# A change to a kernel

A Trainium2 kernel in raw Bass. Each change is traced through the code before it is run; then its result is given, and at the end why.

## The inputs

From the reference program:

~~~python
kernel_name = 'mk_seq_preln_d1_jaxref_r8_f2696e'
_drawn_inputs = setup_inputs
def setup_inputs(seed: int=0):
    np.random.seed(seed)
    _w = jnp.asarray
    def _L0_attn_setup():
        import jax, jax.numpy as jnp
        import numpy as np
        NUM_HEADS = 16
        HIDDEN = 128
        HEAD = HIDDEN // NUM_HEADS
        key = jax.random.key(seed)
        k1, k2 = jax.random.split(key)
        embeddings = jax.random.normal(k1, (4, 256, HIDDEN), dtype=jnp.float32)
        w_qkv = jax.random.normal(k2, (HIDDEN, 3 * HIDDEN), dtype=jnp.float32) * (1.0 / np.sqrt(HIDDEN))
        return {'embeddings': embeddings, 'w_qkv': w_qkv}
    _L0_attn_in = _L0_attn_setup()
    def _L0_ffn_setup():
        import jax, jax.numpy as jnp
        import numpy as np
        EPS = 1e-09
        key = jax.random.key(seed)
        k1, k2, k3, k4 = jax.random.split(key, 4)
        B, T, H, D, E = (2, 256, 128, 128, 8)
        x = jax.random.normal(k1, (B, T, H), dtype=jnp.float32)
        gate_w = jax.random.normal(k2, (E, H), dtype=jnp.float32) * 0.02
        gate_up_proj = jax.random.normal(k3, (E, H, 2 * D), dtype=jnp.float32) * 0.02
        down_proj = jax.random.normal(k4, (E, D, H), dtype=jnp.float32) * 0.02
        return {'x': x, 'gate_w': gate_w, 'gate_up_proj': gate_up_proj, 'down_proj': down_proj}
    _L0_ffn_in = _L0_ffn_setup()
    _d = {'L0_attn_embeddings': _L0_attn_in['embeddings'], 'L0_attn_w_qkv': _L0_attn_in['w_qkv'], 'L0_ffn_gate_w': _L0_ffn_in['gate_w'], 'L0_ffn_gate_up_proj': _L0_ffn_in['gate_up_proj'], 'L0_ffn_down_proj': _L0_ffn_in['down_proj']}
    _x0 = _d['L0_attn_embeddings']
    _d['L0_attn_embeddings'] = jax.random.normal(jax.random.fold_in(jax.random.key(seed), 1), (16, 512, 128), dtype=_x0.dtype)
    del _x0
    return _d
def setup_inputs(seed=0):
    import zlib
    import numpy as np
    out = dict(_drawn_inputs(seed))
    spreads = {}
    factors = {'L0_ffn_gate_w': 8.0, 'L0_ffn_gate_up_proj': 8.0, 'L0_ffn_down_proj': 8.0}
    for name, (base, spread) in spreads.items():
        noise = np.random.default_rng([zlib.crc32(name.encode()), seed]).standard_normal(out[name].shape)
        drawn = base * np.exp(spread * noise) if base else spread * noise
        out[name] = jnp.asarray(drawn.astype(out[name].dtype))
    for name, factor in factors.items():
        out[name] = (out[name] * factor).astype(out[name].dtype)
    return out
~~~

## The kernel

This version passes the check below. Parts that the changes do not touch are left out, as marked.

~~~python
import concourse.bass as bass
from concourse import mybir
from contextlib import ExitStack
FP32 = mybir.dt.float32
BF16 = mybir.dt.bfloat16
FP32R = mybir.dt.float32r
ALU = mybir.AluOpType
ACT = mybir.ActivationFunctionType
AX = mybir.AxisListType
class Step:
    def __init__(self, number, passes, unroll, least, most, batches):
        self.number, self.passes, self.unroll = number, passes, unroll
        self.least, self.most, self.batches = least, most, batches
        self.slot = least % unroll
    def buffer(self, ahead):
        return (self.least + ahead) % self.unroll
    def loads(self, ahead):
        return self.passes * 16 + 16 * ((self.least + ahead) // self.unroll + 1)
    def has(self, ahead):
        first, last = self.least + ahead, self.most + ahead
        assert (0 <= first and last < self.batches) or first == last or last < 0 or first >= self.batches
        return 0 <= first and last < self.batches
    def count(self, per_batch, ahead, k):
        least = per_batch * (self.least + ahead) + k
        if self.least == self.most:
            return max(least, 0)
        assert least > 0
        return self.number * per_batch + (per_batch * ahead + k)
def walk(engine, before, unroll, loops, after, batches):
    for s in before:
        yield Step(s, 0, unroll, s, s, batches)
    first = before[-1] + 1
    with engine.Fori(0, loops) as i:
        for k in range(first, first + unroll):
            yield Step(i * unroll + k, i, unroll, k, k + (loops - 1) * unroll, batches)
    for s in after:
        yield Step(s, 0, unroll, s, s, batches)
# ... lines 38 to 46 left out
):
    B, S, H = x.shape
    E = gate_w.shape[1]
    NH = 16
    D = H // NH
    NT = S // 128
    LN_EPS = 1e-5
    TOP_EPS = 1e-9
    SCALE = float(H) ** -0.5
    Q_PARTS = (0, 0, 0, 1, 1, 2)
    K_PARTS = (0, 1, 2, 0, 1, 0)
    PARTS = 3
    MAX_ROW = 96
    GH = 4
    NG = NH // GH
    UNITS = NG * NT
    HALF = NH // 2
    TILES = NH * NT
    BANKS = 3
    def bank_free(tile):
        if tile >= BANKS:
            return tile - BANKS + 1
        before = [n for n in range(TILES) if n % BANKS == tile]
        return before[-1] + 1 - TILES
    MAX_TILES = [5] * 12 + [4] + [0] * 3
    assert sum(MAX_TILES) == TILES
    AT_CTX, AT_XT, AT_Q, AT_K, AT_V, AT_MAX = 3, 4, 6, 8, 10, 14
    x_v = x.rearrange("b (t p) h -> b p t h", p=128)
    out_v = out.rearrange("b (t p) h -> b p t h", p=128)
    q_scratch = nc.dram_tensor("q_scratch", (2, PARTS, NH, D, S), BF16, kind="Internal").ap()
    k_scratch = nc.dram_tensor("k_scratch", (2, PARTS, NH, D, S), BF16, kind="Internal").ap()
    max_scratch = nc.dram_tensor("max_scratch", (2, PARTS, NH, S), BF16, kind="Internal").ap()
    route_scratch = nc.dram_tensor("route_scratch", (3, E, NT, 128), FP32, kind="Internal").ap()
    with ExitStack() as whole:
        def sem(name, stack=whole):
            return stack.enter_context(nc.semaphore(name))
        def sb(name, shape, dtype, stack=whole):
            return stack.enter_context(nc.sbuf_tensor(name, shape, dtype))
        def ps(name, shape, dtype, stack=whole):
            return stack.enter_context(nc.psum_tensor(name, shape, dtype))
        stood = sem("stood")
        x_all = sb("x_all", [128, B * S], FP32)
        ident = sb("ident", [128, 128], FP32)
# ... lines 90 to 99 left out
        with ExitStack() as one:
            w_sb = sb("w_sb", [128, 3 * H], FP32, one)
            ident_bf = sb("ident_bf", [128, 128], BF16, one)
            xin = sb("xin", [128, 2, NT, H], FP32, one)
            ln_stats = sb("ln_stats", [128, NT, nc.vector.BN_STATS_DIM], FP32, one)
            ln_mv = sb("ln_mv", [128, 2, NT, 2], FP32, one)
            ln_rstd = sb("ln_rstd", [128, 2, NT], FP32, one)
            xn = sb("xn", [128, NT, H], FP32, one)
            xnT = sb("xnT", [128, 2, S], FP32, one)
            q_split = sb("q_split", [128, PARTS, S], BF16, one)
            k_split = sb("k_split", [128, PARTS, S], BF16, one)
            q_rest = sb("q_rest", [128, S], FP32, one)
            k_rest = sb("k_rest", [128, S], FP32, one)
# ... lines 113 to 126 left out
            misc_ps = ps("misc_ps", [128, 512], FP32, one)
            maxT_ps = misc_ps[0:PARTS * NH, 0:S // 2].bitcast(BF16)
            weights_in = sem("weights_in", one)
            moe_weights_in = sem("moe_weights_in", one)
            x_all_in = sem("x_all_in", one)
            w_hi_done = sem("w_hi_done", one)
            xin_in = [sem(f"xin_in{i}", one) for i in range(2)]
            rows_zeroed = sem("rows_zeroed", one)
            earlier_zeroed = sem("earlier_zeroed", one)
            rows_preset = sem("rows_preset", one)
            v_zeroed = sem("v_zeroed", one)
            v_preset = sem("v_preset", one)
            ident_done = sem("ident_done", one)
            stats_done = sem("stats_done", one)
            mv_done = sem("mv_done", one)
            var_done = sem("var_done", one)
            rstd_done = sem("rstd_done", one)
            xn_done = sem("xn_done", one)
            xT_ready = sem("xT_ready", one)
            xnT_done = sem("xnT_done", one)
# ... lines 147 to 149 left out
            q_hi_done = sem("q_hi_done", one)
            k_hi_done = sem("k_hi_done", one)
            q_rest_done = sem("q_rest_done", one)
            k_rest_done = sem("k_rest_done", one)
            q_mid_done = sem("q_mid_done", one)
            k_mid_done = sem("k_mid_done", one)
            q_lo_done = sem("q_lo_done", one)
            k_lo_done = sem("k_lo_done", one)
# ... lines 158 to 180 left out
            def steps(engine):
                return walk(engine, (-2, -1, 0), 2, (B - 4) // 2, range(B - 3, B + 1), B)
            @block.sync
            def _(sp):
                def load_x(b):
                    sp.dma_start(xin[:, b % 2], x_v[b]).then_inc(xin_in[b % 2], 16)
                load_x(0)
                sp.dma_start(ident[:], identity).then_inc(weights_in, 16)
                sp.dma_start(w_sb[:], w_qkv).then_inc(weights_in, 16)
                for st in steps(sp):
                    p = st.slot
                    if st.has(3):
                        sp.wait_ge(xn_done, st.count(1, 1, 1))
                        sp.dma_start(xin[:, (p + 1) % 2], x_v[bass.ds(st.number + 3, 1)].rearrange(
                            "o p t h -> (o p) t h")).then_inc(xin_in[(p + 1) % 2], 16)
                    if st.least == st.most == -2:
                        sp.dma_start(x_all[:].rearrange("p (b t h) -> p b t h", b=B, t=NT),
                                     x_v.rearrange("b p t h -> p b t h")).then_inc(x_all_in, 16)
                        sp.dma_start(w_gu[:], gate_up_proj.rearrange("e h q -> h e q")).then_inc(moe_weights_in, 16)
                        sp.dma_start(w_down[:], down_proj.rearrange("e q h -> q e h")).then_inc(moe_weights_in, 16)
                        sp.dma_start(w_gate[:], gate_w).then_inc(moe_weights_in, 16)
                    if st.has(2):
                        for split, scratch, lo_done, written in (
                                (q_split, q_scratch, q_lo_done, q_written),
                                (k_split, k_scratch, k_lo_done, k_written)):
                            sp.wait_ge(lo_done, st.count(1, 2, 1))
                            for j in range(PARTS):
                                sp.dma_start(scratch[p, j].rearrange("h d s -> (h d) s"),
                                             split[:, j]).then_inc(written, 16)
                        sp.wait_ge(q_written, st.count(48, 2, 48))
                        sp.wait_ge(k_written, st.count(48, 2, 48))
                    def load_rows(half):
                        if st.has(0):
                            sp.wait_ge(scored, st.count(TILES, 0, TILES // 2 * (half + 1)))
                        sp.wait_ge(rows_in[half], st.count(192, 1, 192))
                        h = slice(half * HALF, (half + 1) * HALF)
                        for rows, scratch, parts in ((q_rows, q_scratch, Q_PARTS), (k_rows, k_scratch, K_PARTS)):
                            for n, j in enumerate(parts):
                                sp.dma_start(rows[p][n * D:(n + 1) * D, h, :],
                                             scratch[p, j, h].rearrange("h d s -> d h s")).then_inc(rows_in[half], 16)
                    if st.has(2):
                        if st.least == st.most == -2:
                            sp.wait_ge(rows_preset, 2)
                        load_rows(0)
                    if st.has(1):
                        sp.wait_ge(maxT_done, st.count(1, 1, 1))
                        o = (p + 1) % 2
                        sp.dma_start(max_scratch[o].rearrange("j h s -> (j h) s"), maxT[:]).then_inc(max_written, 16)
                        sp.wait_ge(max_written, st.count(16, 1, 16))
                        sp.dma_start(q_rows[o][MAX_ROW:MAX_ROW + PARTS, :, :], max_scratch[o]).then_inc(max_rows_in, 16)
                    if st.has(2):
                        load_rows(1)
                sp.wait_ge(moe_weights_in, 48)
            @block.gpsimd
            def _(pool):
                nc.gpsimd.memset(minus_half[:], -0.5).then_inc(x1_done, 1)
                nc.gpsimd.memset(k_rows[0][:], 0.0)
                nc.gpsimd.memset(k_rows[1][:], 0.0).then_inc(rows_zeroed, 1)
                nc.gpsimd.memset(earlier[:], 0.0).then_inc(earlier_zeroed, 1)
                pool.wait_ge(earlier_zeroed, 1)
                for e in range(1, E):
                    nc.gpsimd.memset(earlier[:, :, e, 0:e], 1.0)
                for st in steps(pool):
                    p = st.slot
                    if st.least == st.most == B - 3:
                        pool.wait_ge(moe_weights_in, 48)
                        nc.gpsimd.tensor_copy(w_gu_hi[:], w_gu[:])
                        nc.gpsimd.tensor_copy(w_gate_hi[:], w_gate[:]).then_inc(w_hi_done, 1)
                        pool.wait_ge(w_hi_done, 1)
                        nc.gpsimd.tensor_tensor(w_gu_lo[:], w_gu[:], w_gu_hi[:].bitcast(FP32), ALU.subtract)
                        nc.gpsimd.tensor_tensor(w_gate_lo[:], w_gate[:], w_gate_hi[:].bitcast(FP32), ALU.subtract)
                    if st.has(2):
                        pool.wait_ge(mv_done, st.count(1, 2, 1))
                        pool.sem_inc(stood, 1)
                        nc.gpsimd.tensor_scalar(ln_var[:], ln_mv[:, p, :, 1], LN_EPS, None, ALU.add).then_inc(var_done, 1)
                        pool.wait_ge(var_done, st.count(1, 2, 1))
                        pool.sem_inc(stood, 1)
                        nc.gpsimd.tensor_tensor(ln_rstd[:, p], ln_var[:], minus_half[:], ALU.pow).then_inc(rstd_done, 1)
                        pool.wait_ge(rstd_done, st.count(1, 2, 1))
                        pool.sem_inc(stood, 1)
                        pool.wait_ge(xT_ready, st.count(1, 1, 1))
                        pool.sem_inc(stood, 1)
                        for t in range(NT):
                            last = nc.gpsimd.tensor_scalar(xn[:, t], xin[:, p, t], ln_mv[:, p, t, 0:1],
                                                           ln_rstd[:, p, t:t + 1], ALU.subtract, ALU.mult)
                        last.then_inc(xn_done, 1)
                    if st.has(-1):
                        o = (p + 1) % 2
                        if st.least == 1 or st.least == st.most:
                            pool.wait_ge(x_all_in, 16)
                        pool.wait_ge(ctx_done, st.count(NG, -1, NG))
                        pool.sem_inc(stood, 1)
                        here = x_all[:, bass.ds((st.number - 1) * S, S)]
                        nc.gpsimd.tensor_tensor(here, here, ctx_out[:, o].rearrange("p t h -> p (t h)"),
                                                ALU.add).then_inc(x1_done, 1)
                    if st.has(2):
                        for rest, split, rest_done, mid_done, lo_done, written in (
                                (q_rest, q_split, q_rest_done, q_mid_done, q_lo_done, q_written),
                                (k_rest, k_split, k_rest_done, k_mid_done, k_lo_done, k_written)):
                            pool.wait_ge(rest_done, st.count(1, 2, 1))
                            pool.sem_inc(stood, 1)
                            pool.wait_ge(written, st.count(48, 1, 48))
                            pool.sem_inc(stood, 1)
                            nc.gpsimd.tensor_copy(split[:, 1], rest[:]).then_inc(mid_done, 1)
                            pool.wait_ge(mid_done, st.count(1, 2, 1))
                            pool.sem_inc(stood, 1)
                            nc.gpsimd.tensor_tensor(split[:, 2], rest[:], split[:, 1],
                                                    ALU.subtract).then_inc(lo_done, 1)
            @block.vector
            def _(dve):
                nc.vector.memset(q_rows[0][:], 0.0)
                nc.vector.memset(q_rows[1][:], 0.0).then_inc(rows_preset, 1)
                for v in v_ext:
                    last = nc.vector.memset(v[:], 0.0)
                last.then_inc(v_zeroed, 1)
                dve.wait_ge(rows_zeroed, 1)
                for rows in k_rows:
                    last = nc.vector.memset(rows[MAX_ROW:MAX_ROW + PARTS], 1.0)
                last.then_inc(rows_preset, 1)
                dve.wait_ge(weights_in, 32)
                nc.vector.tensor_copy(ident_bf[:], ident[:]).then_inc(ident_done, 1)
                dve.wait_ge(v_zeroed, 1)
                for v in v_ext:
                    last = nc.vector.memset(v[:, :, :, D:D + 1], 1.0)
                last.then_inc(v_preset, 1)
                for st in steps(dve):
                    p, o = st.slot, (st.slot + 1) % 2
                    def normal_stats():
                        dve.wait_ge(xin_in[st.buffer(2)], st.loads(2))
                        dve.wait_ge(mv_done, st.count(1, 1, 1))
                        for t in range(NT):
                            last = nc.vector.bn_stats(ln_stats[:, t], xin[:, p, t])
                        last.then_inc(stats_done, 1)
                        dve.wait_ge(xn_done, st.count(1, 0, 1))
                        dve.wait_ge(stats_done, st.count(1, 2, 1))
                        dve.sem_inc(stood, 1)
                        for t in range(NT):
                            last = nc.vector.bn_aggr(ln_mv[:, p, t], ln_stats[:, t])
                        last.then_inc(mv_done, 1)
                    def rest(split, rest_sb, hi_done, rest_done, lo_done):
                        dve.wait_ge(hi_done, st.count(1, 2, 1))
                        dve.wait_ge(lo_done, st.count(1, 1, 1))
                        nc.vector.tensor_tensor(rest_sb[:], misc_ps[:], split[:, 0],
                                                ALU.subtract).then_inc(rest_done, 1)
                    def normal_ctx(ahead, g):
                        out_p = (p + ahead) % 2
                        view = misc_ps[:].rearrange("p (t j i) -> p t j i", t=NT, j=GH)
                        dve.wait_ge(ctx_ready, st.count(NG, ahead, g + 1))
                        dve.wait_ge(ctx_done, st.count(NG, ahead, g))
                        nc.vector.reciprocal(inv_sum[:], view[:, :, :, D]).then_inc(inv_done, 1)
                        dve.wait_ge(inv_done, st.count(NG, ahead, g + 1))
                        if g == 0:
                            dve.wait_ge(x1_done, st.count(1, ahead - 2, 2))
                        nc.vector.tensor_tensor(
                            ctx_out[:, out_p].rearrange("p t (g j i) -> p t g j i", g=NG, j=GH)[:, :, g],
                            view[:, :, :, 0:D], inv_sum[:].unsqueeze(3).to_broadcast([128, NT, GH, D]),
                            ALU.mult).then_inc(ctx_done, 1)
                    if st.has(2):
                        normal_stats()
                    def between(u):
                        if st.has(2) and u == AT_Q:
                            rest(q_split, q_rest, q_hi_done, q_rest_done, q_lo_done)
                        if st.has(2) and u == AT_K:
                            rest(k_split, k_rest, k_hi_done, k_rest_done, k_lo_done)
                        if u == AT_CTX and st.has(-1):
                            normal_ctx(-1, NG - 1)
                        if u % NT == AT_CTX and u > AT_CTX and st.has(0):
                            normal_ctx(0, u // NT - 1)
                    tile = 0
                    for u in range(UNITS):
# ... lines 351 to 361 left out
                        if u == AT_MAX - 1 and st.has(1):
# ... lines 363 to 366 left out
                            nc.vector.tensor_tensor(max_rest[:], neg_max[:], max_split[:, :, 0],
                                                    ALU.subtract).then_inc(max_rest_done, 1)
                            dve.wait_ge(max_rest_done, st.count(1, 1, 1))
                            nc.vector.tensor_copy(max_split[:, :, 1], max_rest[:]).then_inc(max_mid_done, 1)
                            dve.wait_ge(max_mid_done, st.count(1, 1, 1))
                            nc.vector.tensor_tensor(max_split[:, :, 2], max_rest[:], max_split[:, :, 1],
                                                    ALU.subtract).then_inc(max_split_done, 1)
            @block.scalar
            def _(act):
                for st in steps(act):
                    p, o = st.slot, (st.slot + 1) % 2
                    def take_context(ahead, g):
                        act.wait_ge(pv_done, st.count(UNITS, ahead, NT * (g + 1)))
                        act.wait_ge(ctx_ready, st.count(NG, ahead, g))
                        nc.scalar.copy(ctxT[:], pv_ps[:]).then_inc(ctxT_done, 1)
                    for u in range(UNITS):
                        if u == 1 and st.has(-1):
                            take_context(-1, NG - 1)
                        if u % NT == 1 and u > 1 and st.has(0):
                            take_context(0, u // NT - 1)
                        if u == AT_XT and st.has(2):
                            act.wait_ge(xT_ready, st.count(1, 2, 1))
                            act.wait_ge(v_ready, st.count(1, 0, 1))
                            nc.scalar.copy(xnT[:, p], misc_ps[:]).then_inc(xnT_done, 1)
                        if u == AT_Q and st.has(2):
                            act.wait_ge(q_ready, st.count(1, 2, 1))
                            act.wait_ge(q_written, st.count(48, 1, 48))
                            nc.scalar.copy(q_split[:, 0], misc_ps[:]).then_inc(q_hi_done, 1)
                        if u == AT_K and st.has(2):
                            act.wait_ge(k_ready, st.count(1, 2, 1))
                            act.wait_ge(k_written, st.count(48, 1, 48))
                            nc.scalar.copy(k_split[:, 0], misc_ps[:]).then_inc(k_hi_done, 1)
                        if u == AT_V and st.has(1):
                            act.wait_ge(v_ready, st.count(1, 1, 1))
                            act.wait_ge(v_preset, 1)
                            act.wait_ge(pv_done, st.count(UNITS, -1, UNITS))
                            nc.scalar.copy(v_ext[o][:, :, :, 0:D],
                                           misc_ps[:].rearrange("p (t h d) -> p t h d", t=NT, d=D)).then_inc(v_done, 1)
                        if u == AT_MAX and st.has(1):
                            act.wait_ge(maxT_ready, st.count(1, 1, 1))
                            act.wait_ge(max_written, st.count(16, 0, 16))
                            nc.scalar.copy(maxT[:], maxT_ps).then_inc(maxT_done, 1)
                        if st.has(0):
                            for j in range(GH):
                                act.wait_ge(scored, st.count(TILES, 0, GH * u + j + 1))
                                act.wait_ge(pv_done, st.count(UNITS, 0, u - 1))
                                nc.scalar.activation(probs[:, u % 2, j], score_ps[:, (GH * u + j) % BANKS], ACT.Exp,
                                                     scale=SCALE).then_inc(probs_done, 1)
            @block.tensor
            def _(pe):
                pe.wait_ge(weights_in, 32)
                pe.wait_ge(ident_done, 1)
                for st in steps(pe):
                    p, o = st.slot, (st.slot + 1) % 2
                    def score_for_max(tile):
                        h, t = divmod(tile, NT)
                        if tile % (TILES // 2) == 0:
                            pe.wait_ge(rows_in[tile // (TILES // 2)], st.count(192, 1, 192))
                        pe.wait_ge(max_taken, st.count(TILES, 1, bank_free(tile)))
                        nc.tensor.matmul(max_ps[:, tile % BANKS], q_rows[o][0:MAX_ROW, h, t * 128:(t + 1) * 128],
                                         k_rows[o][0:MAX_ROW, h, :], start=True, stop=True).then_inc(max_scored, 1)
                    def score(u, j):
                        g, t = divmod(u, NT)
                        h = GH * g + j
                        if u == 0 and j == 0:
                            pe.wait_ge(max_rows_in, st.count(16, 0, 16))
                        pe.wait_ge(probs_done, st.count(TILES, 0, bank_free(GH * u + j)))
                        nc.tensor.matmul(score_ps[:, (GH * u + j) % BANKS], k_rows[p][:, h, t * 128:(t + 1) * 128],
                                         q_rows[p][:, h, :], start=True, stop=True).then_inc(scored, 1)
                    def weigh(ahead, u):
                        g, t = divmod(u, NT)
                        pe.wait_ge(probs_done, st.count(TILES, ahead, GH * (u + 1)))
                        if u == 0:
                            pe.wait_ge(v_done, st.count(1, ahead, 1))
                        if t == 0:
                            pe.wait_ge(ctxT_done, st.count(NG, ahead, g))
                        for j in range(GH):
                            last = nc.tensor.matmul(pv_ps[32 * j:32 * j + 32, :], v_ext[(p + ahead) % 2][:, t, GH * g + j],
                                                    probs[:, u % 2, j], start=t == 0, stop=t == NT - 1)
                        last.then_inc(pv_done, 1)
                    def transpose_context(ahead, g):
                        pe.wait_ge(ctxT_done, st.count(NG, ahead, g + 1))
                        for t in range(NT):
                            last = nc.tensor.transpose(misc_ps[:, t * 128:(t + 1) * 128],
                                                       ctxT[:, t * 128:(t + 1) * 128], ident[:])
                        last.then_inc(ctx_ready, 1)
                    tile = 0
                    for u in range(UNITS):
# ... lines 455 to 459 left out
                        if u % NT == AT_CTX and u > AT_CTX and st.has(0):
                            if u == AT_CTX + NT and st.has(2):
                                pe.wait_ge(q_rest_done, st.count(1, 2, 1))
                            if u == AT_CTX + 2 * NT and st.has(1):
                                pe.wait_ge(v_done, st.count(1, 1, 1))
# ... lines 465 to 468 left out
                        if u == AT_XT and st.has(2):
                            pe.wait_ge(xn_done, st.count(1, 2, 1))
                            pe.wait_ge(maxT_done, st.count(1, 0, 1))
                            pe.wait_ge(ctx_done, st.count(NG, -1, NG))
# ... lines 473 to 478 left out
                        if u == AT_K and st.has(2):
                            pe.wait_ge(q_rest_done, st.count(1, 2, 1))
                            pe.wait_ge(ctx_done, st.count(NG, 0, 1))
                            nc.tensor.matmul(misc_ps[:], w_sb[:, H:2 * H], xnT[:, p], start=True, stop=True).then_inc(k_ready, 1)
                        if u == AT_V and st.has(1):
                            if st.has(2):
                                pe.wait_ge(k_rest_done, st.count(1, 2, 1))
                            if st.has(0):
                                pe.wait_ge(ctx_done, st.count(NG, 0, 1))
# ... lines 488 to 511 left out
        with ExitStack() as two:
            RING = 3
# ... lines 514 to 568 left out
            LAG = 2
            AT_CENTRE, AT_XT2, AT_LOGITS, AT_ROUTE, AT_Y, AT_YT = 2, 4, 5, 3, 2, 3
            AT_WEIGHTS = 1
            LINKS_BEFORE = 9
            LINKS = 16
            block = two.enter_context(nc.Block())
            def steps2(engine):
                return walk(engine, (-2, -1, 0), RING, (B - 4) // RING, range(B - 3, B + 1), B)
            def hidden_slot(st, ahead, e):
                return (((st.slot + ahead) % RING) * E + e) % 3
            @block.sync
            def _(sp):
                for i in range(RING):
                    sp.sem_inc(stored[i], 16)
                for st in steps2(sp):
                    p = st.slot
                    if st.has(-1):
                        o = (p + RING - 1) % RING
                        sp.wait_ge(out_done, st.count(1, -1, 2))
                        sp.sem_inc(stood, 1)
                        sp.dma_start(out_v[bass.ds(st.number - 1, 1)].rearrange("o p t h -> (o p) t h"),
                                     out_sb[:, o]).then_inc(stored[o], 16)
                    if st.has(1):
                        o = (p + 1) % RING
                        sp.wait_ge(routeT_done, st.count(1, 1, 1))
                        sp.dma_start(route_scratch[o].rearrange("e t p -> (e t) p"), routeT[:]).then_inc(route_written, 16)
                        sp.wait_ge(route_written, st.count(16, 1, 16))
                        sp.sem_inc(stood, 1)
                        sp.wait_ge(gate_wgt_done, st.count(E, -1, 1))
                        sp.dma_start(route_all[:, o].rearrange("p e s -> p (e s)"),
                                     route_scratch[o].rearrange("e t p -> (e t p)").partition_broadcast(128)
                                     ).then_inc(route_in[o], 16)
                for i in range(RING):
                    sp.wait_ge(stored[i], 16 + 16 * len(range(i, B, RING)))
            @block.gpsimd
            def _(pool):
                for st in steps2(pool):
                    p = st.slot
                    for e in range(E):
                        if st.has(0):
                            n = e % 2
                            if e == 0:
                                pool.wait_ge(route_in[st.buffer(0)], st.loads(0))
                            pool.wait_ge(gate_act_done, st.count(E, 0, e + 1))
                            pool.sem_inc(stood, 1)
                            pool.wait_ge(hidden_done, st.count(E, 0, e - 1))
                            pool.sem_inc(stood, 1)
                            nc.gpsimd.tensor_tensor(gate_wgt[:, n], gate_act[:, n], route_all[:, p, e],
                                                    ALU.mult).then_inc(gate_wgt_done, 1)
                        if e == 0 and st.has(2):
                            pool.wait_ge(mv_done, st.count(1, 2, 1))
                            pool.sem_inc(stood, 1)
                            pool.wait_ge(xn_done, st.count(1, 1, 1))
                            pool.sem_inc(stood, 1)
                            nc.gpsimd.tensor_scalar(ln_var[:], ln_mv[:, :, 1], LN_EPS, None, ALU.add).then_inc(var_done, 1)
                            pool.wait_ge(var_done, st.count(1, 2, 1))
                            pool.sem_inc(stood, 1)
                            nc.gpsimd.tensor_tensor(ln_rstd[:], ln_var[:], minus_half[:], ALU.pow).then_inc(rstd_done, 1)
            @block.vector
            def _(dve):
                dve.sem_inc(out_done, 1)
                for st in steps2(dve):
# ... lines 631 to 633 left out
                    def link(instruction, ahead=2):
                        instruction.then_inc(dve_link, 1)
                        links[ahead] += 1
                        dve.wait_ge(dve_link, st.count(LINKS, ahead, links[ahead]))
                    def normalise():
                        at = (st.number + 2) * S
                        tiles = [x_all[:, bass.ds(at + t * H, H)] for t in range(NT)]
                        for t in range(NT):
                            last = nc.vector.bn_stats(ln_stats[:, t], tiles[t])
                        last.then_inc(stats_done, 1)
                        dve.wait_ge(stats_done, st.count(1, 2, 1))
                        dve.sem_inc(stood, 1)
                        for t in range(NT - 1):
                            nc.vector.bn_aggr(ln_mv[:, t], ln_stats[:, t])
                        nc.vector.bn_aggr(ln_mv[:, NT - 1], ln_stats[:, NT - 1]).then_inc(mv_done, 1)
                    def centre():
                        at = (st.number + 2) * S
                        tiles = [x_all[:, bass.ds(at + t * H, H)] for t in range(NT)]
                        dve.wait_ge(rstd_done, st.count(1, 2, 1))
                        dve.wait_ge(xT_ready, st.count(1, 1, 1))
                        for t in range(NT):
                            last = nc.vector.tensor_scalar(xn[:, t], tiles[t], ln_mv[:, t, 0:1], ln_rstd[:, t:t + 1],
                                                           ALU.subtract, ALU.mult)
                        last.then_inc(xn_done, 1)
                    def spread(v):
                        return v[:].unsqueeze(2).to_broadcast([128, NT, E])
                    def softmax_shift():
                        dve.wait_ge(logits_ready, st.count(1, 2, 1))
                        link(nc.vector.reduce_max(top[:], logits, AX.X))
                        nc.vector.tensor_tensor(prob[:], logits, spread(top), ALU.subtract).then_inc(logits_shifted, 1)
                    def softmax_divide():
                        dve.wait_ge(exp_done, st.count(1, 2, 1))
                        link(nc.vector.reduce_sum(norm[:], prob[:], AX.X))
                        link(nc.vector.reciprocal(norm[:], norm[:]))
                        link(nc.vector.tensor_tensor(prob[:], prob[:], spread(norm), ALU.mult))
                    def compare():
                        mine = prob[:].unsqueeze(3).to_broadcast([128, NT, E, E])
                        other = prob[:].unsqueeze(2).to_broadcast([128, NT, E, E])
                        nc.vector.tensor_tensor(beats[:], other, mine, ALU.is_gt)
                        link(nc.vector.tensor_tensor(ties[:], other, mine, ALU.is_equal))
                        link(nc.vector.tensor_tensor(ties[:], ties[:], earlier[:], ALU.mult))
                    def keep_two():
                        link(nc.vector.tensor_tensor(beats[:], beats[:], ties[:], ALU.add))
                        link(nc.vector.reduce_sum(rank[:], beats[:], AX.X))
                        link(nc.vector.scalar_tensor_tensor(out=prob[:], in0=rank[:], scalar=1.5, in1=prob[:],
                                                            op0=ALU.is_lt, op1=ALU.mult))
                    def normalise_weights():
                        link(nc.vector.reduce_sum(norm[:], prob[:], AX.X), 1)
                        link(nc.vector.tensor_scalar(norm[:], norm[:], TOP_EPS, None, ALU.add), 1)
                        link(nc.vector.reciprocal(norm[:], norm[:]), 1)
                        link(nc.vector.tensor_tensor(prob[:], prob[:], spread(norm), ALU.mult), 1)
                        link(nc.vector.reduce_sum(norm[:], prob[:], AX.X), 1)
                        link(nc.vector.tensor_scalar(norm[:], norm[:], TOP_EPS, None, ALU.add), 1)
                        link(nc.vector.reciprocal(norm[:], norm[:]), 1)
                        assert links[1] == LINKS
                        dve.wait_ge(routeT_ready, st.count(1, 0, 1))
                        nc.vector.tensor_tensor(route[:].rearrange("p e t -> p t e"), prob[:], spread(norm),
                                                ALU.mult).then_inc(route_done, 1)
                    def hide(ahead, e):
                        dve.wait_ge(gate_wgt_done, st.count(E, ahead, e + 1))
                        dve.wait_ge(up_ready, st.count(E, ahead, e + 1))
                        dve.wait_ge(down_done, st.count(E, ahead, e - 2))
                        nc.vector.tensor_tensor(hidden[:, hidden_slot(st, ahead, e)], up_ps[:, e % 2], gate_wgt[:, e % 2],
                                                ALU.mult).then_inc(hidden_done, 1)
                    for e in range(E):
                        if e == 0 and st.has(-1):
# ... lines 700 to 706 left out
                        if st.has(2):
                            if e == AT_CENTRE:
                                centre()
                            if e == AT_XT2:
                                dve.wait_ge(xnT_hi_done, st.count(1, 2, 1))
                                nc.vector.tensor_tensor(xnT_lo[:, front], xT_ps[:], xnT_hi[:, front].bitcast(FP32),
                                                        ALU.subtract).then_inc(xnT_lo_done, 1)
                            if e == AT_LOGITS:
                                softmax_shift()
# ... lines 716 to 728 left out
            def _(act):
                for st in steps2(act):
                    p = st.slot
                    front = (p + 2) % RING
                    for e in range(E):
                        if e == AT_Y and st.has(-1):
                            act.wait_ge(down_done, st.count(E, -1, E))
                            act.wait_ge(yt_ready, st.count(1, -2, 2))
                            nc.scalar.copy(yT[:], y_ps[:]).then_inc(yT_done, 1)
                        if e == AT_XT2 and st.has(2):
                            act.wait_ge(xT_ready, st.count(1, 2, 1))
                            act.wait_ge(up_ready, st.count(E, -1, E))
                            nc.scalar.copy(xnT_hi[:, front], xT_ps[:]).then_inc(xnT_hi_done, 1)
                        if e == AT_ROUTE and st.has(1):
                            act.wait_ge(routeT_ready, st.count(1, 1, 1))
                            act.wait_ge(route_written, st.count(16, 0, 16))
                            nc.scalar.copy(routeT[:], routeT_ps).then_inc(routeT_done, 1)
                        if st.has(0):
                            act.wait_ge(gate_ready, st.count(E, 0, e + 1))
                            act.wait_ge(gate_wgt_done, st.count(E, 0, e - 1))
                            nc.scalar.activation(gate_act[:, e % 2], gate_ps[:, e % 2], ACT.Silu).then_inc(gate_act_done, 1)
                        if e == AT_LOGITS and st.has(2):
                            act.wait_ge(logits_shifted, st.count(1, 2, 1))
                            nc.scalar.activation(prob[:], prob[:], ACT.Exp).then_inc(exp_done, 1)
            @block.tensor
            def _(pe):
                pe.sem_inc(yt_ready, 1)
                for st in steps2(pe):
                    p = st.slot
                    front = (p + 2) % RING
                    def project(where, e, columns):
                        nc.tensor.matmul(where, w_gu_hi[:, e, columns], xnT_hi[:, p], start=True, stop=False)
                        nc.tensor.matmul(where, w_gu_hi[:, e, columns], xnT_lo[:, p], start=False, stop=False)
                        return nc.tensor.matmul(where, w_gu_lo[:, e, columns], xnT_hi[:, p], start=False, stop=True)
                    def down(ahead, e):
                        pe.wait_ge(hidden_done, st.count(E, ahead, e + 1))
                        if e == 0:
                            pe.wait_ge(yT_done, st.count(1, ahead - 1, 1))
                        nc.tensor.matmul(y_ps[:], w_down[:, e], hidden[:, hidden_slot(st, ahead, e)], start=e == 0,
                                         stop=e == E - 1).then_inc(down_done, 1)
                    for e in range(E):
                        if e == AT_XT2 and st.has(2):
                            pe.wait_ge(xn_done, st.count(1, 2, 1))
                            pe.wait_ge(xnT_lo_done, st.count(1, 1, 1))
                            for t in range(NT):
                                last = nc.tensor.transpose(xT_ps[:, t * 128:(t + 1) * 128], xn[:, t], ident[:])
                            last.then_inc(xT_ready, 1)
                        if e == AT_LOGITS and st.has(2):
                            pe.wait_ge(xnT_lo_done, st.count(1, 2, 1))
                            pe.wait_ge(routeT_done, st.count(1, 1, 1))
                            for t in range(NT):
                                tokens = slice(t * 128, (t + 1) * 128)
                                where = route_ps[:, t * E:(t + 1) * E]
                                nc.tensor.matmul(where, xnT_hi[:, front, tokens], w_gate_hi[:], start=True, stop=False)
                                nc.tensor.matmul(where, xnT_hi[:, front, tokens], w_gate_lo[:], start=False, stop=False)
                                last = nc.tensor.matmul(where, xnT_lo[:, front, tokens], w_gate_hi[:],
                                                        start=False, stop=True)
                            last.then_inc(logits_ready, 1)
                        if e == AT_ROUTE and st.has(1):
                            pe.wait_ge(route_done, st.count(1, 1, 1))
                            nc.tensor.transpose(routeT_ps, route[:].rearrange("p e t -> p (e t)"), ident[:]).then_inc(routeT_ready, 1)
                        if e == AT_YT and st.has(-1):
                            pe.wait_ge(yT_done, st.count(1, -1, 1))
                            pe.wait_ge(out_done, st.count(1, -2, 2))
                            for t in range(NT):
                                last = nc.tensor.transpose(yt_ps[:, t * 128:(t + 1) * 128], yT[:, t * 128:(t + 1) * 128], ident[:])
                            last.then_inc(yt_ready, 1)
                        if st.has(0):
                            pe.wait_ge(gate_act_done, st.count(E, 0, e - 1))
                            project(gate_ps[:, e % 2], e, slice(0, H)).then_inc(gate_ready, 1)
                            pe.wait_ge(hidden_done, st.count(E, 0, e - 1))
                            project(up_ps[:, e % 2], e, slice(H, 2 * H)).then_inc(up_ready, 1)
                        if e < LAG and st.has(-1):
                            down(-1, E - LAG + e)
                        if e >= LAG and st.has(0):
                            down(0, e - LAG)
_INS = ['L0_attn_embeddings', 'L0_attn_w_qkv', 'L0_ffn_gate_w', 'L0_ffn_gate_up_proj', 'L0_ffn_down_proj']
_OUTS = [((16, 512, 128), 'float32')]
def kernel(**inputs):
# ... lines 808 to 813 left out
    for name in _INS + ['identity']:
# ... lines 815 to 819 left out
        args.append(nc.dram_tensor(f"in_{name}_dram", a.shape, _mybir.dt.from_np(a.dtype), kind="ExternalInput").ap())
    for i, (shape, dtype) in enumerate(_OUTS):
        dt = _mybir.dt.from_np(_np.dtype(dtype))
        args.append(nc.dram_tensor(f"out_{i}_dram", shape, dt, kind="ExternalOutput").ap())
# ... lines 824 to 828 left out
~~~

## The check

Each version is built for the chip and then run in the instruction-level simulator with its race detector on. The run must end, and the outputs must be finite and agree with the reference within bounds. A version can fail by a data race, a semaphore race, a deadlock, NaN or inf, wrong values, a read of memory that it has not written, or a refusal by the build. The simulator fills memory that was never written with NaN and refuses most reads of bytes that still belong to an earlier tile.

## Change 1, to the kernel above

~~~diff
--- before.py
+++ after.py
@@ -131,9 +131,9 @@
             x_all_in = sem("x_all_in", one)
             w_hi_done = sem("w_hi_done", one)
             xin_in = [sem(f"xin_in{i}", one) for i in range(2)]
-            rows_zeroed = sem("rows_zeroed", one)
             earlier_zeroed = sem("earlier_zeroed", one)
-            rows_preset = sem("rows_preset", one)
+            q_rows_preset = sem("q_rows_preset", one)
+            k_rows_preset = sem("k_rows_preset", one)
             v_zeroed = sem("v_zeroed", one)
             v_preset = sem("v_preset", one)
             ident_done = sem("ident_done", one)
@@ -219,14 +219,14 @@
                                 sp.dma_start(rows[p][n * D:(n + 1) * D, h, :],
                                              scratch[p, j, h].rearrange("h d s -> d h s")).then_inc(rows_in[half], 16)
                     if st.has(2):
-                        if st.least == st.most == -2:
-                            sp.wait_ge(rows_preset, 2)
                         load_rows(0)
                     if st.has(1):
                         sp.wait_ge(maxT_done, st.count(1, 1, 1))
                         o = (p + 1) % 2
                         sp.dma_start(max_scratch[o].rearrange("j h s -> (j h) s"), maxT[:]).then_inc(max_written, 16)
                         sp.wait_ge(max_written, st.count(16, 1, 16))
+                        if st.least == st.most and st.least < 1:
+                            sp.wait_ge(q_rows_preset, st.least + 2)
                         sp.dma_start(q_rows[o][MAX_ROW:MAX_ROW + PARTS, :, :], max_scratch[o]).then_inc(max_rows_in, 16)
                     if st.has(2):
                         load_rows(1)
@@ -234,14 +234,13 @@
             @block.gpsimd
             def _(pool):
                 nc.gpsimd.memset(minus_half[:], -0.5).then_inc(x1_done, 1)
-                nc.gpsimd.memset(k_rows[0][:], 0.0)
-                nc.gpsimd.memset(k_rows[1][:], 0.0).then_inc(rows_zeroed, 1)
                 nc.gpsimd.memset(earlier[:], 0.0).then_inc(earlier_zeroed, 1)
                 pool.wait_ge(earlier_zeroed, 1)
                 for e in range(1, E):
                     nc.gpsimd.memset(earlier[:, :, e, 0:e], 1.0)
                 for st in steps(pool):
                     p = st.slot
+                    first = st.least == st.most == -2
                     if st.least == st.most == B - 3:
                         pool.wait_ge(moe_weights_in, 48)
                         nc.gpsimd.tensor_copy(w_gu_hi[:], w_gu[:])
@@ -256,6 +255,7 @@
                         pool.wait_ge(var_done, st.count(1, 2, 1))
                         pool.sem_inc(stood, 1)
                         nc.gpsimd.tensor_tensor(ln_rstd[:, p], ln_var[:], minus_half[:], ALU.pow).then_inc(rstd_done, 1)
+                    if st.has(2) and not first:
                         pool.wait_ge(rstd_done, st.count(1, 2, 1))
                         pool.sem_inc(stood, 1)
                         pool.wait_ge(xT_ready, st.count(1, 1, 1))
@@ -273,7 +273,7 @@
                         here = x_all[:, bass.ds((st.number - 1) * S, S)]
                         nc.gpsimd.tensor_tensor(here, here, ctx_out[:, o].rearrange("p t h -> p (t h)"),
                                                 ALU.add).then_inc(x1_done, 1)
-                    if st.has(2):
+                    if st.has(2) and not first:
                         for rest, split, rest_done, mid_done, lo_done, written in (
                                 (q_rest, q_split, q_rest_done, q_mid_done, q_lo_done, q_written),
                                 (k_rest, k_split, k_rest_done, k_mid_done, k_lo_done, k_written)):
@@ -286,25 +286,16 @@
                             pool.sem_inc(stood, 1)
                             nc.gpsimd.tensor_tensor(split[:, 2], rest[:], split[:, 1],
                                                     ALU.subtract).then_inc(lo_done, 1)
+                    if st.least == st.most == -1:
+                        for rows in k_rows:
+                            last = nc.gpsimd.memset(rows[MAX_ROW:], 1.0)
+                        last.then_inc(k_rows_preset, 1)
             @block.vector
             def _(dve):
-                nc.vector.memset(q_rows[0][:], 0.0)
-                nc.vector.memset(q_rows[1][:], 0.0).then_inc(rows_preset, 1)
-                for v in v_ext:
-                    last = nc.vector.memset(v[:], 0.0)
-                last.then_inc(v_zeroed, 1)
-                dve.wait_ge(rows_zeroed, 1)
-                for rows in k_rows:
-                    last = nc.vector.memset(rows[MAX_ROW:MAX_ROW + PARTS], 1.0)
-                last.then_inc(rows_preset, 1)
-                dve.wait_ge(weights_in, 32)
-                nc.vector.tensor_copy(ident_bf[:], ident[:]).then_inc(ident_done, 1)
-                dve.wait_ge(v_zeroed, 1)
-                for v in v_ext:
-                    last = nc.vector.memset(v[:, :, :, D:D + 1], 1.0)
-                last.then_inc(v_preset, 1)
+                nc.vector.memset(q_rows[0][MAX_ROW:], 0.0).then_inc(q_rows_preset, 1)
                 for st in steps(dve):
                     p, o = st.slot, (st.slot + 1) % 2
+                    first = st.least == st.most == -2
                     def normal_stats():
                         dve.wait_ge(xin_in[st.buffer(2)], st.loads(2))
                         dve.wait_ge(mv_done, st.count(1, 1, 1))
@@ -317,11 +308,17 @@
                         for t in range(NT):
                             last = nc.vector.bn_aggr(ln_mv[:, p, t], ln_stats[:, t])
                         last.then_inc(mv_done, 1)
-                    def rest(split, rest_sb, hi_done, rest_done, lo_done):
+                    def rest(split, rest_sb, hi_done, rest_done, mid_done, lo_done):
                         dve.wait_ge(hi_done, st.count(1, 2, 1))
                         dve.wait_ge(lo_done, st.count(1, 1, 1))
                         nc.vector.tensor_tensor(rest_sb[:], misc_ps[:], split[:, 0],
                                                 ALU.subtract).then_inc(rest_done, 1)
+                        if first:
+                            dve.wait_ge(rest_done, 1)
+                            nc.vector.tensor_copy(split[:, 1], rest_sb[:]).then_inc(mid_done, 1)
+                            dve.wait_ge(mid_done, 1)
+                            nc.vector.tensor_tensor(split[:, 2], rest_sb[:], split[:, 1],
+                                                    ALU.subtract).then_inc(lo_done, 1)
                     def normal_ctx(ahead, g):
                         out_p = (p + ahead) % 2
                         view = misc_ps[:].rearrange("p (t j i) -> p t j i", t=NT, j=GH)
@@ -337,11 +334,27 @@
                             ALU.mult).then_inc(ctx_done, 1)
                     if st.has(2):
                         normal_stats()
+                    if first:
+                        nc.vector.memset(v_ext[0][:], 0.0)
+                        nc.vector.memset(v_ext[1][:], 0.0).then_inc(v_zeroed, 1)
+                        dve.wait_ge(rstd_done, 1)
+                        for t in range(NT):
+                            last = nc.vector.tensor_scalar(xn[:, t], xin[:, p, t], ln_mv[:, p, t, 0:1],
+                                                           ln_rstd[:, p, t:t + 1], ALU.subtract, ALU.mult)
+                        last.then_inc(xn_done, 1)
+                        dve.wait_ge(weights_in, 32)
+                        nc.vector.tensor_copy(ident_bf[:], ident[:]).then_inc(ident_done, 1)
+                        dve.wait_ge(v_zeroed, 1)
+                        for v in v_ext:
+                            last = nc.vector.memset(v[:, :, :, D:D + 1], 1.0)
+                        last.then_inc(v_preset, 1)
                     def between(u):
                         if st.has(2) and u == AT_Q:
-                            rest(q_split, q_rest, q_hi_done, q_rest_done, q_lo_done)
+                            rest(q_split, q_rest, q_hi_done, q_rest_done, q_mid_done, q_lo_done)
                         if st.has(2) and u == AT_K:
-                            rest(k_split, k_rest, k_hi_done, k_rest_done, k_lo_done)
+                            rest(k_split, k_rest, k_hi_done, k_rest_done, k_mid_done, k_lo_done)
+                            if first:
+                                nc.vector.memset(q_rows[1][MAX_ROW:], 0.0).then_inc(q_rows_preset, 1)
                         if u == AT_CTX and st.has(-1):
                             normal_ctx(-1, NG - 1)
                         if u % NT == AT_CTX and u > AT_CTX and st.has(0):
@@ -430,6 +443,8 @@
                         h = GH * g + j
                         if u == 0 and j == 0:
                             pe.wait_ge(max_rows_in, st.count(16, 0, 16))
+                            if st.least == st.most == 0:
+                                pe.wait_ge(k_rows_preset, 1)
                         pe.wait_ge(probs_done, st.count(TILES, 0, bank_free(GH * u + j)))
                         nc.tensor.matmul(score_ps[:, (GH * u + j) % BANKS], k_rows[p][:, h, t * 128:(t + 1) * 128],
                                          q_rows[p][:, h, :], start=True, stop=True).then_inc(scored, 1)
~~~

### Trace

1. The hunks, in order.
 - Semaphores: `rows_zeroed` and `rows_preset` go; `q_rows_preset` and `k_rows_preset` come.
 - Sync: `wait_ge(rows_preset, 2)` before `load_rows(0)` goes; a wait on `q_rows_preset` precedes the max-row load into `q_rows[o][96:99]`.
 - Pool start: both whole-tensor memsets of `k_rows` go.
 - Pool loop: at step -2 the `xn` block and the mid/lo split block are skipped; after step -1 `rows[MAX_ROW:]` of both `k_rows` is set to 1.0.
 - Vector start: the whole-tensor `q_rows` memsets, the `k_rows` ones and the `v_ext` and `ident_bf` setup go; only `q_rows[0][MAX_ROW:]` is zeroed.
 - Vector step -2: `rest` also makes mid and lo; `v_ext`, `xn` and `ident_bf` are done after `normal_stats`; `q_rows[1][MAX_ROW:]` is zeroed at `AT_K`.
 - Tensor: `k_rows_preset` is awaited before the first score.

2. Sync hunk. At step -2, `slot` is 0 and `st.has(1)` is batch -1, so no max-row load happens. At step -1, slot is 1 and o = 0: the wait is `q_rows_preset >= 1`, met by the first vector memset, of `q_rows[0]`. At step 0, o = 1: the wait is `>= 2`, met by the memset of `q_rows[1]` at step -2, `AT_K`. Both increments come from the in-order vector queue, and the second has further waits before it, so value 1 means buffer 0. The DMA writes partitions 96 to 98 after the zeroing. Closed by `sp.wait_ge(q_rows_preset, st.least + 2)`.

3. Does dropping `rows_preset` before `load_rows(0)` race? The row loads write `rows[p][n * D:(n + 1) * D, h, :]`. H = 128 and NH = 16, so D = 8; n runs 0 to 5. Partitions written are 0..7, 8..15, 16..23, 24..31, 32..39 and 40..47. The memsets now touch 96..127 only. The partition sets are disjoint, so no pair needs ordering here.

4. Pool at step -2. It waits `mv_done >= 1`, writes `ln_var`, waits `var_done >= 1`, and computes `ln_rstd[:, 0]` with `rstd_done` to 1. The pool no longer waits on that here; vector does, with `dve.wait_ge(rstd_done, 1)`. At step -1 pool rewrites `ln_var` after `mv_done >= 2`. Can that overtake the earlier `pow`, which reads `ln_var`? The second `mv_done` comes from vector's step -1 `bn_aggr`, behind its wait on `rstd_done`. The order holds.

5. Vector at step -2. `normal_stats` waits `xin_in[0] >= 16`, and for `mv_done` and `xn_done` on zero. Then the `v_ext` memsets, the `rstd_done` wait and four `tensor_scalar` writes of `xn` follow, with `xn_done` to 1. Operands are SBUF fp32 with fp32 `[P,1]` pointers, both of the same dtype. `ln_mv` was written by vector itself, and the `rstd_done` wait passes through pool's `mv_done` wait. Then `weights_in >= 32`, `ident_bf` and `ident_done` follow. The PE waits for `ident_done` at its start; nothing that vector awaits up to that point comes from the PE, so there is no cycle.

6. Do two engines incrementing `xn_done` meet a wait wrongly? Vector gives 1. Pool's first is at step -1, behind `xT_ready >= 1`, which the PE raises after `xn_done >= 1`. Ordered. That same wait protects `xn` from overwriting before the transposes have read it.

7. `rest` at step -2: `q_hi_done >= 1`, the subtract, `rest_done` to 1, a self-wait, copy to `split[:, 1]`, `mid_done` to 1, a self-wait, the subtract to `split[:, 2]`, `lo_done` to 1. Each same-engine read-after-write has its semaphore wait, which the Trainium skill's VectorE page requires. Pool's step -1 waits `rest_done >= 2`; vector's second `rest` waits `lo_done >= 1` first. Pool's `written` wait is 48 at that step, so the split buffers have been drained. Sync's `lo_done >= 1` lets the stores start. Clean for both q and k.

8. `v_ext`: zeroed, `v_zeroed` to 1, wait, column D set to 1.0, `v_preset` to 1. ACT's first write of columns 0..D waits for `v_preset`. Closed.

9. `k_rows[..][96:]` set to 1.0 at pool's step -1, partitions 96..127. The PE waits `k_rows_preset >= 1` at step 0. In k, rows 99..127 used to be 0 and are now 1; q there is 0, so the products are 0. Max scoring reads `0:MAX_ROW`, away from these. A memset from 96 over 32 partitions starts at a quadrant.

10. Removed memsets: who now writes partitions 48..95 of `q_rows` and `k_rows`? Before, `memset(q_rows[0][:], 0.0)` and its three siblings filled all rows. From step 3, the DMAs end at 47: `len(Q_PARTS)` = 6 times 8 = 48. The memsets start at 96, and the max-row load at 96. No printed writer touches 48..95 of any of the four buffers. Their declarations and a few vector and tensor lines are left out, but every printed preset of these tensors is in the diff.

11. Who reads them? `score_for_max` takes `q_rows[o][0:MAX_ROW, h, ...]` and `k_rows[o][0:MAX_ROW, h, :]`, with MAX_ROW still 96. At step -1, o = 0, tile 0 waits `rows_in[0] >= 192`, which is 12 DMAs of 16 covering rows 0..47 of q and k for half 0, and then contracts over 96 partitions. Forty-eight of those, 48 to 95, were never written. `score` also contracts all rows of both tensors. Could the sum be harmless if the other side is zero there? Neither side is: both are unwritten, and the simulator's fill is NaN, so each product is NaN and the column sum with it.

12. Is anything met before that? Steps 2 to 9 gave no race or cycle. The first max matmul for batch 0 is the first consumer of `k_rows` and `q_rows`, and it runs in step -1 on every schedule.

13. Weighing. The moved waits hold up. The certain fault is the narrowing of the presets to `[MAX_ROW:]`, while the row loads fill just 48 of the 96 partitions that the max matmul contracts. The expected failure is a matmul operand with bytes never written, first in `score_for_max` at step -1. Seen from the results it would surface as NaN in the maxima, the exponentials and the output, so E is the near alternative; the cause is the unwritten read.

Verdict before the run: it reads memory that it has not written, or goes out of bounds (chance of passing: 3 in 100).

### Result

The version read memory that it had not written, or went out of bounds.

~~~text
RuntimeError: Attempt to read data for sbuf tensor q_rows0 (id: 30) accessed memory that's partially uninitialized
~~~

## Trying a fix

Steps 10 and 11 found this fault: `q_rows0` in the message is `q_rows[0]`, whose partitions 48 to 95 no printed line writes and `score_for_max` contracts at step -1. The other three row buffers share the gap. Laid by a memset, the zeros must precede row loads, since partition 48 starts no quadrant.

~~~diff
--- before.py
+++ after.py
@@ -220,4 +220,7 @@
                                              scratch[p, j, h].rearrange("h d s -> d h s")).then_inc(rows_in[half], 16)
                     if st.has(2):
+                        if st.least == st.most and st.least < 0:
+                            sp.wait_ge(q_rows_preset, st.least + 3)
+                            sp.wait_ge(k_rows_preset, 1)
                         load_rows(0)
                     if st.has(1):
@@ -256,4 +259,7 @@
                         pool.sem_inc(stood, 1)
                         nc.gpsimd.tensor_tensor(ln_rstd[:, p], ln_var[:], minus_half[:], ALU.pow).then_inc(rstd_done, 1)
+                    if first:
+                        nc.gpsimd.memset(k_rows[0][0:MAX_ROW], 0.0)
+                        nc.gpsimd.memset(k_rows[1][0:MAX_ROW], 0.0).then_inc(k_rows_preset, 1)
                     if st.has(2) and not first:
                         pool.wait_ge(rstd_done, st.count(1, 2, 1))
@@ -293,5 +299,5 @@
             @block.vector
             def _(dve):
-                nc.vector.memset(q_rows[0][MAX_ROW:], 0.0).then_inc(q_rows_preset, 1)
+                nc.vector.memset(q_rows[0][:], 0.0).then_inc(q_rows_preset, 1)
                 for st in steps(dve):
                     p, o = st.slot, (st.slot + 1) % 2
@@ -355,5 +361,5 @@
                             rest(k_split, k_rest, k_hi_done, k_rest_done, k_mid_done, k_lo_done)
                             if first:
-                                nc.vector.memset(q_rows[1][MAX_ROW:], 0.0).then_inc(q_rows_preset, 1)
+                                nc.vector.memset(q_rows[1][:], 0.0).then_inc(q_rows_preset, 1)
                         if u == AT_CTX and st.has(-1):
                             normal_ctx(-1, NG - 1)
@@ -445,5 +451,5 @@
                             pe.wait_ge(max_rows_in, st.count(16, 0, 16))
                             if st.least == st.most == 0:
-                                pe.wait_ge(k_rows_preset, 1)
+                                pe.wait_ge(k_rows_preset, 2)
                         pe.wait_ge(probs_done, st.count(TILES, 0, bank_free(GH * u + j)))
                         nc.tensor.matmul(score_ps[:, (GH * u + j) % BANKS], k_rows[p][:, h, t * 128:(t + 1) * 128],
~~~

All four buffers gain zeros in 48 to 95. The wider zeroing overlaps the loads, so sync waits for `q_rows_preset` 1 and then 2, and for `k_rows_preset` 1. The ones make `k_rows_preset` 2, which the first score awaits. Neither awaited memset depends on the load that it gates, so no cycle appears. The remaining risk is a second fault of the startup moves, or a left-out line. Chance of passing: 88 in 100.

The patched version failed with a data race.

~~~text
RaceCondition: Serialization hazard (Pool instruction with Q7 core 6 writing SBUF partitions 96-111 then Pool instruction with Q7 core 0 writing SBUF partitions 96-111): the earlier instruction is Pool instruction #28 and engine Pool is only synchronized with Pool instructions through #27 when the current instruction issues; two Q7 cores both reading, or both writing, the same 16 SBUF partitions at the same time can corrupt data and hang the Pool engine (seen on trn2 hardware). Make the Pool engine wait for the earlier instruction's completion before it issues the current one.
Earlier instruction:
I-436 :  PL TensorTensor out=[dt.bfloat16@k_split_set+1024:[[1536, 128], [1, 512]]] in=[dt.float32@k_rest_set:[[512, 128], [1, 512]], dt.bfloat16@k_split_set+512:[[1536, 128], [1, 512]]] op=AluOpType.subtract  update:S[k_lo_done]++1
Current instruction:
[cut]
~~~

### A second try, on top of the first

The unwritten read is gone, and a fault of change 1 that it hid now shows. The message pairs Pool instruction #28, the `k_split` subtract that raises `k_lo_done`, with a write by core 0 to partitions 96-111; the cut hides its text. Only the ones memset of `rows[MAX_ROW:]` fits: it starts at 96, so core 0 serves 96-111, which core 6 served in the subtract over 128 partitions. Pool stands synchronized through #27, since nothing awaits `k_lo_done` before that memset. The repair awaits `k_lo_done` 2: vector gave 1 at step -2 and Pool gives the other. The same slip follows: at step 0 the 128-partition `ln_var` instruction can meet the ones memset with cores exchanged, so Pool also awaits `k_rows_preset` 2. The two ones memsets share one core mapping.

~~~diff
--- before.py
+++ after.py
@@ -294,7 +294,11 @@
                                                     ALU.subtract).then_inc(lo_done, 1)
                     if st.least == st.most == -1:
+                        pool.wait_ge(k_lo_done, st.count(1, 2, 1))
+                        pool.sem_inc(stood, 1)
                         for rows in k_rows:
                             last = nc.gpsimd.memset(rows[MAX_ROW:], 1.0)
                         last.then_inc(k_rows_preset, 1)
+                        pool.wait_ge(k_rows_preset, 2)
+                        pool.sem_inc(stood, 1)
             @block.vector
             def _(dve):
~~~

Pool finishes the subtract before core 0 takes 96-111, and finishes the ones before a full-width instruction follows. Both counts are reached by work already issued: vector's first `k_lo_done` plus Pool's, and the zero and ones presets of `k_rows`. No cycle can form. The zero memsets start at partition 0 and keep the usual core mapping. A further hidden fault remains possible, but the printed order shows none. Chance of passing: 88 in 100.

The patched version passed the check.

The pass bears out both causes; the patched version was not run on a chip. The patch cures both faults. It takes back the narrowing of the presets and keeps them moved in time for three of the four buffers. It also gives up the free start of the row loads at steps -2 and -1 and Pool's overlap around the ones memset. Sync's later `q_rows_preset` waits become redundant. No run tested the `k_rows_preset` wait on Pool alone. "nothing awaits `k_lo_done`" holds for Pool only: sync's `sp.wait_ge(lo_done, st.count(1, 2, 1))` awaits it.

## Why change 1 failed

A matmul contracts over each partition of its operands, so each needs a writer. Before the change, `memset(q_rows[0][:], 0.0)` and its three siblings supplied those that the loads leave out. That `score_for_max` made the refused read is likely but not shown; `score` reads them later too.

A chip would be harmed by the code itself: a matmul sums over its partitions, so leftover bytes on both sides would enter the scores (not run). The refusal rule comes from the check and its message.

The second rule: Pool's queue order does not hold its cores together. In a compute instruction the cores are counted from the operand's start partition, so two Pool instructions with different start partitions can give the same 16 partitions to two different cores. Where they do, and both write or both read there, or the later reads what the earlier wrote, a completion wait or an explicit drain is needed between the two. Where they share no partitions, this rule asks for none. Before the change vector laid the ones, and Pool's whole-tensor memsets started at partition 0.

The trace in hindsight. The forecast of the first result was right. Step 10 decided it, and step 11 found the reader. The result settles step 13's doubt: the read itself was refused before any NaN could reach an output.

Step 9 missed the second fault. It checked the values and the quadrant of the ones memset, but not which core serves partitions 96 to 111 in it and in the instruction before it. So step 12's "Steps 2 to 9 gave no race or cycle" is true of what they looked at, but not of the change.

One small slip stands in step 8, "columns 0..D": ACT writes `0:D`, columns 0 to 7, and column 8 is the preset one. Its conclusion holds.

Step 12's "in step -1 on every schedule", step 10's search and the upper bound 127 in steps 3 and 9 rest partly on left-out lines: the `score_for_max` call and the tensors' declarations.

To carry over. When a change narrows a whole-buffer preset to a slice, list the partitions that the remaining writers cover and compare them with the full partition range each matmul contracts. When it moves a slice's preset to Pool, compare the start partitions of the neighbouring Pool instructions too.
